# A change to a kernel

A Trainium2 kernel in raw Bass. Each change is traced through the code before it is run; then its result is given, and at the end why.

## The inputs

From the reference program:

~~~python
kernel_name = 'mk_macaron_d1_jaxref_r4_24a286'
~~~

The reference program's inputs, by name, type and shape:

~~~text
L0_attn_x: float32 [2, 2048, 256]
L0_attn_Wq: float32 [256, 256]
L0_attn_bq: float32 [256]
L0_attn_Wk: float32 [256, 256]
L0_attn_bk: float32 [256]
L0_attn_Wv: float32 [256, 256]
L0_attn_bv: float32 [256]
L0_attn_Wo: float32 [256, 256]
L0_attn_bo: float32 [256]
L0_ffn_gate_w: float32 [16, 256]
L0_ffn_Wg: float32 [16, 512, 256]
L0_ffn_Wu: float32 [16, 512, 256]
L0_ffn_Wd: float32 [16, 256, 512]
L0_ffn_Ws_g: float32 [512, 256]
L0_ffn_Ws_u: float32 [512, 256]
L0_ffn_Ws_d: float32 [256, 512]
~~~

## The kernel

This version passes the check below. Parts that the changes do not touch are left out, as marked.

~~~python
from contextlib import ExitStack
import numpy as np
B, S, D = 2, 2048, 256
N = B * S
P = 128
NT = N // P
TPB = S // P
NQ = NT // 4
E, F = 16, 512
CAP = S * 2 // E
H, HD = 16, 16
VW = HD + 1
DC = D // P
FC = F // P
# ... lines 15 to 33 left out
class Signal:
# ... lines 35 to 39 left out
    def done(self, ins):
        self.part(ins, self.by)
    def bump(self, eng):
        eng.sem_inc(self.sem, self.by)
        self.total += self.by
    def at(self, n):
        return self.sem, self.base + int(n * self.by)
    def wait(self, eng, n):
        if n > 0:
            eng.wait_ge(*self.at(n))
class Steps:
    def __init__(self, sem, names):
        self.sem, self.names, self.K = sem, names, len(names)
        self.at = {n: k for k, n in enumerate(names)}
# ... lines 54 to 58 left out
    def wait(self, eng, name, i, d=0):
        v = self.value(name, i, d)
        if isinstance(v, int) and v <= 0:
            return
        eng.wait_ge(self.sem, v)
    def done(self, ins, name):
        assert self.names[self.next] == name, (self.names[self.next], name)
        self.next = (self.next + 1) % self.K
        ins.then_inc(self.sem, 1)
    def skip(self, eng, i, names):
        first = self.at[names[0]]
        v = i * self.K + first
        if v > 0:
            eng.wait_ge(self.sem, v)
# ... lines 73 to 75 left out
        eng.sem_inc(self.sem, len(names))
def passes(eng, n, body, tail=1):
    body(0)
    if n > tail + 1:
        with eng.Fori(1, n - tail) as i:
# ... lines 81 to 83 left out
class Program:
# ... lines 85 to 103 left out
        at = self.nc.sbuf_base + -self.nc.sbuf_base % 32
# ... lines 105 to 108 left out
    def settle(self, eng):
        eng.sem_inc(self.settled, 1)
# ... lines 111 to 121 left out
    def load_stack(self, eng, dst, a, b, head, sem):
        tab, ds = self.head_rows(a, b), self.bass.ds
        for lo, n in ((0, 2 * HD), (2 * HD, HD)) if a == 0 else ((0, HD), (HD, 2 * HD)):
            eng.dma_start(dst[lo:lo + n, :].bitcast(self.f32), tab[0:n, ds(head - b * H, 1), :]).then_inc(sem, 16)
# ... lines 126 to 129 left out
    def load_constants(self, st):
# ... lines 131 to 158 left out
        with self.scope() as t, nc.Block() as blk:
# ... lines 160 to 175 left out
            def _(dve):
# ... lines 177 to 191 left out
                dve.tensor_tensor(self.gate[:, :, at + E:at + 2 * E], gate[:, :, :], self.gate[:, :, at:at + E].bitcast(self.f32),
                                  ALU.subtract).then_inc(s_cast, 1)
                dve.wait_ge(s_cast, 3)
    def ffn(self, x, out, first=0, ready=0, lead=False):
        nc, ALU, ACT, AX, bass = self.nc, self.ALU, self.ACT, self.AX, self.bass
        f32, f32r, bf16 = self.f32, self.f32r, self.bf16
        J, NI, W = NQ, NQ + E, 4 * P
        KN = 6
        with self.scope() as t, nc.Block() as blk:
            KB = 1024
# ... lines 202 to 205 left out
            raw = [t.sb("raw_g", [P, DC, F]), t.sb("raw_u", [P, DC, F])]
            columns_at = [region(f"columns{h}", 32 * KB) for h in range(2)]
            raw.append(t.sb("raw_d", [P, FC, D]))
            assert nc.sbuf_base == base + XQ_AT
            hidden_at = region("hidden", 32 * KB)
            weights_at.append(region("weights1", 24 * KB))
            XT = [columns_at[h]("XT", [P, J, DC, W], f32r) for h in range(2)]
            wts = [weights_at[k]("wts", [P, 6, DC * F], f32r) for k in range(2)]
            xn_all = weights_at[0]("xn", [P, KN, 4, D], f32)
            hT = [hidden_at(f"hT{h}", [P, 2, FC, W], f32r, 16 * KB * h) for h in range(2)]
            xq_all = hidden_at("xq", [P, J, 4, D], f32)
            gl, hf = t.sb("gl", [P, 2, W]), t.sb("hf", [P, 2, W])
            eo = t.sb("eo", [P, 2, 4, D])
            xr = t.sb("xr", [P, 2, 4, ROW])
            wt = t.sb("wt", [P, 2, 4])
            scores = t.sb("scores", [P, 4, B, 4, E])
            rows = t.sb("rows", [P, 4, P])
            idx = t.sb("idx", [P, E, B, CAP // P], self.i32)
            st6, mv = t.sb("st6", [P, 2, 4, 6]), t.sb("mv", [P, 2, 4, 2])
            std, rstd, shift = (t.sb(n_, [P, 2, 4]) for n_ in ("std", "rstd", "shift"))
            mx = t.sb("mx", [P, NT])
            cand, either, drop = (t.sb(n_, [P, 1], self.i32) for n_ in ("cand", "either", "drop"))
            ge, cnt = t.sb("ge", [P, 4 * P], bf16), t.sb("cnt", [P, 1])
            pGU = t.ps("pGU", [P, 4, W])
            pD = t.ps("pD", [P, 2, 2, D])
            pX, pC = t.ps("pX", [P, W]), t.ps("pC", [P, W])
            spare = xr[:, :, :, :].rearrange("p k q w -> p k (q w)")
            lg, dif, ex = (spare[:, k, o:o + NT * E].rearrange("p (t e) -> p t e", e=E)
                           for k, o in ((0, 0), (0, NT * E), (1, 0)))
            lgT = spare[:, 1, NT * E:NT * E + W]
            pL = lambda b: pD[:, b, :, :].rearrange("p r d -> p (r d)")
            by_tile = lambda b: (pX, pC)[b][:, :].rearrange("p (t h e) -> p t e h", h=2, e=E)
            pT = lambda q, c: pGU[:, 2 * (q % 2) + c, :]
            pG, pU = (lambda b: pGU[:, b, :]), (lambda b: pGU[:, 2 + b, :])
            turned = lambda c: (pX, pC)[c][:, :]
            held = lambda q: self.acc[:, 4 * (q % 4):4 * (q % 4) + 4, :]
            ring = lambda q: (q - (ready > 0)) % KN
            kept = [sum(ring(q) == k for q in range(ready, J)) for k in range(KN)]
            def xq(q):
                return held(q) if ready else (self.first_x if q < first else xq_all)[:, q, :, :]
            def xn(q):
                if q < ready:
                    return self.xn_ahead[:, q, :, :] if q < AHEAD else held(q)
                return xn_all[:, ring(q), :, :]
            def weight(k, w, h):
                return wts[k][:, 2 * w + h, :].rearrange("p (c f) -> p c f", c=FC if w == 2 else DC)
            slot = lambda s: 1 if s < J else s % 2
            column = lambda s: s if s < J else s % 2
            sig = self.counter
            s_x = [sig(f"x{q}", 16) for q in range(J)]
            s_raw = [sig(f"raw{w}", 16) for w in range(3)]
            s_stored = [sig(f"stored{k}", 16) for k in range(KN)]
            s_scores = sig("scores_stored", 16 * 4 * B)
            s_res = [sig(f"res{k}", 16) for k in range(2)]
            s_so = [sig(f"shared_out{k}", 16) for k in range(2)]
            s_rows = [sig(f"gathered{k}", 64) for k in range(2)]
            s_sc = [sig(f"scattered{k}", 64) for k in range(2)]
            s_lg, s_lgT = sig("pe_lg"), sig("act_lgT")
            s_LT, s_L, s_turned, s_T, s_G, s_U, s_D, s_tot, s_rpe = (sig("pe_" + n_) for n_ in
                ("LT", "L", "rows", "T", "G", "U", "D", "tot", "route"))
            s_std, s_xn, s_xh, s_ex, s_gelu, s_hh, s_wh = (sig("act_" + n_) for n_ in
                ("std", "xn", "xh", "ex", "gelu", "hh", "wh"))
# ... lines 268 to 274 stand in the diff
            search = {at: n for n, at in enumerate(hooks[:NBITS])}
            TE = TPB * E
            G = P // WQ
            NG = E // G
            FAR, ROUND = 4096.0, float(3 << 22)
            diag = t.sb("diag", [P, B * E])
            thr, need = t.sb("thr", [P, B, E]), t.sb("need", [P, B, E])
            gt, eq, sel = (t.sb(n_, [P, B, TPB, E], bf16) for n_ in ("gt", "eq", "sel"))
            TG = 4
            NTG = TPB // TG
            in_group = t.sb("in_group", [P, B, NTG, E], bf16)
            hi, lo = t.sb("hi", [P, B * TE], bf16), t.sb("lo", [P, B * TE], bf16)
            own = t.sb("own", [P, B, NG, WQ, G])
            found = t.sb("found", [P, B, NG, 2, G])
            best = t.sb("best", [P, 1], self.i32)
            rank, quot = spare[:, 0, 0:B * TE], spare[:, 0, B * TE:2 * B * TE]
            fits = spare[:, 1, 0:B * TE].rearrange("p (b t e) -> p b t e", b=B, e=E)
            mine = spare[:, 1, B * TE:2 * B * TE].rearrange("p (c w g) -> p c w g", w=8, g=G)
            hot_hi = columns_at[0]("hot_hi", [P, TPB * NG, WQ, G], self.f16)
            hot_lo = columns_at[0]("hot_lo", [P, WQ, TE], self.f16, 8 * KB)
            tok = columns_at[1]("tok", [P, WQ, TE], self.f16)
            flat = lambda a_: a_[:, :, :, :].rearrange("p b t e -> p (b t e)")
            by_expert = pC[:, 0:B * E].rearrange("p (b e) -> p b e", e=E)
            p_rank = pC[:, :].rearrange("p (b t e) -> p b t e", b=B, e=E)
            p_tok = pC[:, 0:NG * WQ * G].rearrange("p (n w) -> p n w", n=NG)
            linked = [0]
            by_four = lambda a_: a_.rearrange("p (j t) e -> p j t e", t=4)
            def link(v, m):
                linked[0] += 1
                s_v.done(m)
                s_v.wait(v, linked[0])
            def grouped(v, mask):
                with nc.allow_low_precision(reason="counts up to four"):
                    link(v, v.tensor_reduce(in_group[:, :, :, :].rearrange("p b g e -> p (b g) e"),
                                            mask[:, :, :, :].rearrange("p b (g r) e -> p (b g) e r", r=TG), AX.X, ALU.add))
            def thresholds(v):
                s_go.done(v.tensor_scalar(diag[:, :], self.pick, best[:, :].bitcast(f32), None, ALU.mult))
            def masks(v):
                v.wait_ge(*s_rpe.at(1))
                link(v, v.tensor_copy(thr[:, :, :], by_expert))
                for b in range(B):
                    tb = thr[:, b, :].unsqueeze(1).unsqueeze(1).to_broadcast([P, 4, 4, E])
                    v.tensor_tensor(by_four(gt[:, b, :, :]), scores[:, :, b, :, :], tb, ALU.is_gt)
                    m = v.tensor_tensor(by_four(eq[:, b, :, :]), scores[:, :, b, :, :], tb, ALU.is_equal)
                link(v, m)
                s_go.bump(v)
                grouped(v, eq)
            def needed(v):
                v.wait_ge(*s_rpe.at(2))
                s_go.done(v.tensor_scalar(need[:, :, :], by_expert, -1.0, float(CAP), ALU.mult, ALU.add))
            def select(v):
                v.wait_ge(*s_rpe.at(3))
                for b in range(B):
                    nb = need[:, b, :].unsqueeze(1).to_broadcast([P, TPB, E])
                    m = v.tensor_tensor(fits[:, b, :, :], p_rank[:, b, :, :], nb, ALU.is_le)
                link(v, m)
                link(v, v.tensor_tensor(flat(fits), flat(fits), flat(eq), ALU.mult))
                link(v, v.tensor_tensor(flat(sel), flat(fits), flat(gt), ALU.add))
                grouped(v, sel)
                s_go.bump(v)
            def slots(v):
# ... lines 336 to 339 left out
            def digits(v):
                link(v, v.tensor_scalar(quot, quot, ROUND, None, ALU.add))
                link(v, v.tensor_scalar(quot, quot, ROUND, None, ALU.subtract))
# ... lines 343 to 425 left out
            def split_lo(eng, k, w, by):
                by.done(eng.tensor_tensor(weight(k, w, 1), raw[w][:, :, :], weight(k, w, 0).bitcast(f32), ALU.subtract))
            @blk.sync
            def _(sp):
# ... lines 430 to 448 left out
                for w in range(3):
                    s_wls.wait(sp, w + 1)
# ... lines 451 to 474 left out
                    s_so[k].wait(sp, J // 2 + 1)
            @blk.tensor
            def _(t_):
                def turn_x(q):
                    if q >= ready:
                        t_.wait_ge(*s_xn.at(q - ready + 1))
                    elif q < AHEAD:
                        t_.wait_ge(*self.s_ahead.at(q + 1))
                    else:
                        t_.wait_ge(*self.s_norm.at(q + 1))
                    s_xh.wait(t_, 2 * (q - 1))
                    s_xl.wait(t_, 2 * (q - 1))
                    for j in range(4):
                        for c in range(DC):
                            m = t_.transpose(pT(q, c)[:, j * P:(j + 1) * P], xn(q)[:, j, c * P:(c + 1) * P], self.ident[:, :])
                    s_LT.done(m)
                def logits(q):
                    t_.wait_ge(*s_xl.at(2 * (q + 1)))
                    b, r = q // 4, q % 4
                    for c in range(DC):
                        for h in range(2):
                            m = t_.matmul(pL(b), self.gate[:, c, (3 - r) * 2 * E:(3 - r) * 2 * E + P], XT[h][:, q, c, :],
                                          start=(r, c, h) == (0, 0, 0), stop=(r, c, h) == (3, DC - 1, 1))
                    s_L.done(m)
                def turn_logits(b):
                    t_.wait_ge(*s_lgT.at(b + 1))
                    for j in range(4):
                        m = t_.transpose((pX, pC)[b][:, j * P:(j + 1) * P], lgT[:, j * P:(j + 1) * P], self.ident[:, :])
                    s_lg.done(m)
                def side(s, h):
                    if h == "l":
                        turn_logits(1)
                    if (s, h) in search:
                        s_cnt.wait(t_, search[s, h] + 1)
                        s_tot.done(t_.matmul(pC[:, 0:1], self.same_expert[:, :], cnt[:, :], start=True, stop=True))
                    for step in route_pe.get((s, h), []):
                        step(t_)
                def gu(s, f, hook={}):
                    i = s - 1
                    n, k, col = 4 * i + f, slot(i), column(i)
                    if f == 0:
                        s_xl.wait(t_, 2 * max(i + 1, J))
                        if i < J:
                            t_.wait_ge(*s_wls.at(2))
                        else:
                            s_wl.wait(t_, 3 * (i - J) + 2)
                    for w, (ps, user, by) in enumerate(((pG, s_gelu, s_G), (pU, s_mul, s_U))):
                        user.wait(t_, n - 1)
                        for c in range(DC):
                            cols = slice(f * P, (f + 1) * P)
                            m = self.product3(t_, ps(f % 2), weight(k, w, 0)[:, c, cols], weight(k, w, 1)[:, c, cols],
                                              XT[0][:, col, c, :], XT[1][:, col, c, :], c == 0, c == DC - 1)
                            if c == DC - 1:
                                by.done(m)
                            if (w, c) in hook:
                                side(s, hook[w, c])
                def rows_down(d, q, c, to):
                    k = slot(d)
                    rows_ = slice(q * P, (q + 1) * P)
                    return self.product3(t_, to, hT[0][:, d % 2, c, rows_], hT[1][:, d % 2, c, rows_],
                                         weight(k, 2, 0)[:, c, :], weight(k, 2, 1)[:, c, :], c == 0, c == FC - 1)
# ... lines 536 to 542 stand in the diff
                            s_wl.wait(t_, 3 * (d - J) + 3)
                        if d == 0:
                            t_.wait_ge(*s_soft.at(B))
                    s_ev.wait(t_, 2 * (d - 1) + h + 1)
                    for q in (2 * h, 2 * h + 1):
                        for c in range(FC):
                            m = rows_down(d, q, c, pD[:, q // 2, q % 2, :])
                            if (q, c) == (2 * h + 1, FC - 1):
                                s_D.done(m)
# ... lines 552 to 564 stand in the diff
                        s_Dq.done(m)
                def turn(item, c):
                    if c == 0:
                        s_rows[item % 2].wait(t_, (item - J) // 2 + 1)
                    if item > J:
                        s_xl.wait(t_, 2 * (item - 1) + c + 1)
                    for q in range(4):
                        m = t_.transpose(turned(c)[:, q * P:(q + 1) * P], xr[:, item % 2, q, c * P:(c + 1) * P], self.ident[:, :])
                    s_T.done(m)
                for q in range(J + 2):
                    if q < J:
                        turn_x(q)
                    if q >= 2:
                        logits(q - 2)
                    if q == J - 1:
                        turn_logits(0)
                for s in range(1, J + 1):
                    gu(s, 0, {(0, 1): "a"} if s > 1 else {(0, 0): "l"})
                    gu(s, 1, {(0, 1): "b"} if s > 1 else {})
                    if s == 1:
                        t_.wait_ge(*s_soft.at(B))
                        for j in range(4):
                            m = t_.transpose(pX[:, j * P:(j + 1) * P], scores[:, j, :, :, :].rearrange("p b t e -> p (b t e)"),
                                             self.ident[:, :])
                        s_turned.done(m)
                    if 1 < s < J:
                        down(s, 0, {(0, 1): "c", (1, 3): "d"})
                        down(s, 1, {(3, 2): "e"})
                    gu(s, 2, {(1, 0): "f"} if s > 1 else {(0, 1): "c"})
                    gu(s, 3, {(0, 1): "g"} if s > 1 else {(0, 0): "f", (1, 1): "g"})
                down(J, 0, {(0, 1): "c", (1, 3): "d"})
                down(J, 1, {(3, 2): "e"})
                down(J + 1, 0)
                down(J + 1, 1)
                turn(J, 0)
                turn(J, 1)
                for s in range(J + 1, NI + 2):
                    if s <= NI:
                        gu(s, 0)
                        gu(s, 1)
                    if s < NI:
                        turn(s, 0)
                        turn(s, 1)
                    if s > NI:
                        last_down(NI - 1)
                    elif s > J + 1:
                        down(s, 0)
                        down(s, 1)
                    if s <= NI:
                        gu(s, 2)
                        gu(s, 3)
                if lead:
                    for _ in range(WARM):
                        t_.matmul(pG(0)[:, 0:P], self.ones[:, :], self.ones[:, :],
                                  start=True, stop=True)
            @blk.scalar
            def _(a):
                def deviation(q):
                    n = q - ready
                    a.wait_ge(*s_mv.at(n + 1))
                    s_rstd.wait(a, n - 1)
# ... lines 626 to 655 left out
                def hidden(s, f):
# ... lines 657 to 664 left out
                    s_hh.done(a.activation(hT[0][:, i % 2, f, :], hf[:, f % 2, :], ACT.Copy))
# ... lines 666 to 731 left out
            def _(v):
# ... lines 733 to 737 left out
                    for j in range(4):
                        m = v.bn_stats(st6[:, n % 2, j, :], xq(q)[:, j, :])
                    s_st6.done(m)
                    v.wait_ge(*s_st6.at(n + 1))
                    s_std.wait(v, n - 1)
                    s_shift.wait(v, n - 1)
                    self.settle(v)
                    for j in range(4):
                        m = v.bn_aggr(mv[:, n % 2, j, :], st6[:, n % 2, j, :])
                    s_mv.done(m)
                def scale(q):
                    n = q - ready
                    v.wait_ge(*s_std.at(n + 1))
                    s_xn.wait(v, n - 1)
                    s_rstd.done(v.reciprocal(rstd[:, n % 2, :], std[:, n % 2, :]))
                    v.wait_ge(*s_rstd.at(n + 1))
                    s_shift.done(v.scalar_tensor_tensor(shift[:, n % 2, :], mv[:, n % 2, :, 0], -1.0, rstd[:, n % 2, :],
                                                        ALU.mult, ALU.mult))
                def low_columns(q):
                    for c in range(DC):
                        v.wait_ge(*s_xh.at(2 * q + c + 1))
                        s_xl.done(v.tensor_tensor(XT[1][:, q, c, :], pT(q, c), XT[0][:, q, c, :].bitcast(f32), ALU.subtract))
                def softmax_in(b):
                    ts = slice(b * TPB, (b + 1) * TPB)
                    v.wait_ge(*s_lg.at(b + 1))
                    link(v, v.tensor_reduce(lg[:, ts, :], by_tile(b), AX.X, ALU.add))
                    link(v, v.tensor_reduce(mx[:, ts], lg[:, ts, :], AX.X, ALU.max))
                    s_dif.done(v.tensor_tensor(dif[:, ts, :], lg[:, ts, :], mx[:, ts].unsqueeze(2).to_broadcast([P, TPB, E]),
                                               ALU.subtract))
                def softmax_out(b):
                    ts = slice(b * TPB, (b + 1) * TPB)
                    v.wait_ge(*s_ex.at(b + 1))
                    v.wait_ge(*s_dif.at(b + 1))
                    link(v, v.tensor_reduce(mx[:, ts], ex[:, ts, :], AX.X, ALU.add))
                    link(v, v.reciprocal(mx[:, ts], mx[:, ts]))
                    total = mx[:, ts].rearrange("p (t j) -> p j t", j=4).unsqueeze(3).to_broadcast([P, 4, 4, E])
                    s_soft.done(v.tensor_tensor(scores[:, :, b, :, :], ex[:, ts, :].rearrange("p (t j) e -> p j t e", j=4), total, ALU.mult))
                def decide(n):
                    v.wait_ge(*s_tot.at(n + 1))
                    link(v, v.scalar_tensor_tensor(drop[:, :], pC[:, 0:1], float(CAP), self.powers[:, n:n + 1], ALU.is_lt, ALU.mult))
                    if n == NBITS - 1:
                        link(v, v.tensor_tensor(best[:, :], cand[:, :], drop[:, :], ALU.bitwise_xor))
                    else:
                        link(v, v.tensor_tensor(cand[:, :], either[:, :], drop[:, :], ALU.bitwise_xor))
                def side(s, h):
                    n = search.get((s, h))
                    if n is not None:
                        if n == 0:
                            link(v, v.tensor_copy(cand[:, :], self.bits[:, 0:1]))
                        else:
                            decide(n - 1)
                        s_cnt.done(v.tensor_scalar(ge[:, :], rows[:, :, :].rearrange("p j k -> p (j k)"), cand[:, :].bitcast(f32),
                                                   None, ALU.is_ge, ALU.add, accum_out=cnt[:, :]))
                        if n + 1 < NBITS:
                            link(v, v.tensor_tensor(either[:, :], cand[:, :], self.bits[:, n + 1:n + 2], ALU.bitwise_or))
                    elif hooks.index((s, h)) == NBITS if (s, h) in hooks else False:
                        decide(NBITS - 1)
                    for step in route_dve.get((s, h), []):
                        step(v)
                def mul(s, f):
                    n = 4 * (s - 1) + f
# ... lines 799 to 805 stand in the diff
                    v.wait_ge(*s_hh.at(4 * i + f + 1))
                    s_hl.done(v.tensor_tensor(hT[1][:, i % 2, f, :], hf[:, f % 2, :], hT[0][:, i % 2, f, :].bitcast(f32), ALU.subtract))
                def gathered(item):
                    for c in range(DC):
                        v.wait_ge(*s_xh.at(2 * item + c + 1))
                        s_xl.done(v.tensor_tensor(XT[1][:, column(item), c, :], turned(c),
                                                  XT[0][:, column(item), c, :].bitcast(f32), ALU.subtract))
                def evacuate(s, h):
                    d = s - 2
                    k = d % 2
                    if h == 0:
                        if d < J:
                            v.wait_ge(*s_res[k].at(d // 2 + 1))
                        else:
                            s_so[k].wait(v, J // 2)
                            s_sc[k].wait(v, (d - J) // 2)
                            s_wt.wait(v, d - J + 1)
                    v.wait_ge(*s_D.at(2 * d + h + 1))
                    for r in range(2):
                        q = 2 * h + r
                        if d < J:
                            m = v.scalar_tensor_tensor(eo[:, k, q, :], pD[:, h, r, :], 0.5, eo[:, k, q, :], ALU.mult, ALU.add)
                        else:
                            m = v.tensor_scalar(eo[:, k, q, :], pD[:, h, r, :], wt[:, k, q:q + 1], 0.5, ALU.mult, ALU.mult)
                    s_ev.done(m)
                def evacuate_last(d):
                    k = d % 2
                    s_sc[k].wait(v, (d - J) // 2)
                    s_wt.wait(v, d - J + 1)
                    for q in range(4):
                        v.wait_ge(*s_Dq.at(q + 1))
                        s_evq.done(v.tensor_scalar(eo[:, k, q, :], own_bank(q), wt[:, k, q:q + 1], 0.5,
                                                   ALU.mult, ALU.mult))
                def gate_weights(item):
                    s_ev.wait(v, 2 * (item - 1))
                    col = xr[:, item % 2, :, :].rearrange("p q w -> p w q")[:, D + item - J:D + item - J + 1, :]
                    s_wt.done(v.tensor_copy(wt[:, item % 2, :].unsqueeze(1), col))
                def split(item, w):
                    s_wh.wait(v, 3 * (item - J + 1) + w + 1)
                    split_lo(v, slot(item), w, s_wl)
                if ready:
                    statistics(ready)
                    statistics(ready + 1)
                    scale(ready)
                    low_columns(0)
                    scale(ready + 1)
                    statistics(ready + 2)
                    low_columns(1)
                    scale(ready + 2)
                    for q in range(2, J):
                        low_columns(q)
                    softmax_in(0)
                    for k in range(4):
                        self.s_out[k].wait(v, 2)
                    v.wait_ge(*self.s_table.at(READY))
                else:
                    for q in range(J + 3):
                        if q < J:
                            statistics(q)
                        if q >= 3:
                            low_columns(q - 3)
                        if q < J:
                            scale(q)
                        if q == J + 1:
                            softmax_in(0)
                softmax_out(0)
                softmax_in(1)
                softmax_out(1)
                for s in range(1, J + 1):
                    side(s, "b")
                    mul(s, 0)
                    if s == 1:
                        v.wait_ge(*s_turned.at(1))
                        s_rowed.done(v.tensor_copy(rows[:, :, :], pX[:, :].rearrange("p (j k) -> p j k", k=P)))
                        v.wait_ge(*s_rowed.at(1))
# ... lines 881 to 888 stand in the diff
                    if s > 1:
                        evacuate(s, 0)
                    side(s, "f")
                    if s > 1:
                        evacuate(s, 1)
                    side(s, "g")
# ... lines 895 to 902 stand in the diff
                low(J, 2)
                side(J, "f")
                mul(J, 3)
                side(J + 1, "a")
                low(J, 3)
                evacuate(J, 0)
                evacuate(J, 1)
                evacuate(J + 1, 0)
                gathered(J)
                evacuate(J + 1, 1)
                gate_weights(J)
                for s in range(J + 1, NI + 2):
                    if s < NI:
                        split(s, 0)
                    if s <= NI:
                        mul(s, 0)
                        mul(s, 1)
                        low(s, 0)
                        low(s, 1)
                    if s < NI:
                        gathered(s)
                        split(s, 1)
                    if s > NI:
                        evacuate_last(NI - 1)
                    elif s > J + 1:
                        evacuate(s, 0)
                        evacuate(s, 1)
                    if s < NI:
                        gate_weights(s)
                        split(s, 2)
                    if s <= NI:
                        mul(s, 2)
                        mul(s, 3)
                        low(s, 2)
                        low(s, 3)
                if lead:
                    self.counter("proj_w", 16).wait(v, 2)
                    s_wh.wait(v, 3 * (E + 1) + 1)
                    s_wl.done(v.tensor_tensor(self.lead_w[1][:, :, :], self.qkv_raw[:, :, :], self.lead_w[0][:, :, :].bitcast(f32),
                                              ALU.subtract))
                    self.counter("proj_x_lead0", 16).wait(v, 1)
                    s_mv.wait(v, J)
                    for j in range(4):
                        m = v.bn_stats(st6[:, J % 2, j, :], self.lead_x[0][:, j, :])
                    s_st6.done(m)
                    s_st6.wait(v, J + 1)
                    s_std.wait(v, J)
                    self.settle(v)
                    for j in range(4):
                        m = v.bn_aggr(mv[:, J % 2, j, :], st6[:, J % 2, j, :])
                    s_mv.done(m)
                    s_std.wait(v, J + 1)
                    s_rstd.done(v.reciprocal(self.lead[:, 0, :], std[:, J % 2, :]))
                    s_rstd.wait(v, J + 1)
                    s_shift.done(v.scalar_tensor_tensor(self.lead[:, 1, :], mv[:, J % 2, :, 0], -1.0, self.lead[:, 0, :],
                                                        ALU.mult, ALU.mult))
                    s_shift.wait(v, J + 1)
            @blk.gpsimd
            def _(g):
                def gather(item):
                    k, e = item % 2, item - J
                    if e >= 2:
                        s_T.wait(g, 2 * (e - 1))
                        s_wt.wait(g, e - 1)
                    self.settle(g)
                    rows_ = idx[:, e, :, :].rearrange("p b h -> p (b h)")
                    for q in range(4):
                        s_rows[k].part(g.indirect_dma_start(xr[:, k, q, :], None, self.table[:, :],
                                                            bass.IndirectOffsetOnAxis(rows_[:, q:q + 1], 0)), 16)
                def scatter(item):
                    k, e = item % 2, item - J
                    if e == 0:
                        for n_ in range(2):
                            s_so[n_].wait(g, J // 2)
                    else:
                        s_sc[1 - k].wait(g, (e - 1) // 2 + 1)
                    rows_ = idx[:, e, :, :].rearrange("p b h -> p (b h)")
                    for q in range(4):
                        if item == NI - 1:
                            g.wait_ge(*s_evq.at(q + 1))
                            self.settle(g)
                        elif q % 2 == 0:
                            g.wait_ge(*s_ev.at(2 * item + q // 2 + 1))
                            self.settle(g)
                        sent = g.indirect_dma_start(out, bass.IndirectOffsetOnAxis(rows_[:, q:q + 1], 0), eo[:, k, q, :],
                                                    None, compute_op=ALU.add)
                        if item == NI - 1 and q < 2:
                            s_so[q].done(sent)
                        else:
                            s_sc[k].part(sent, 16)
                def split_shared(w):
                    if ready:
                        s_raw[w].wait(g, 1)
                        s_wh.done(g.tensor_copy(weight(1, w, 0), raw[w][:, :, :]))
                    s_wh.wait(g, w + 1)
                    n = weight(1, w, 0).shape[1] // 2
                    for half in range(2):
                        part = slice(half * n, (half + 1) * n)
                        m = g.tensor_tensor(weight(1, w, 1)[:, part, :], raw[w][:, part, :], weight(1, w, 0)[:, part, :].bitcast(f32),
                                            ALU.subtract)
                    s_wls.done(m)
                for q in range(ready, J):
                    if ready:
                        split_shared(q - ready)
                    g.wait_ge(*s_xn.at(q - ready + 1))
                    if not ready and q >= KN:
                        s_stored[q % KN].wait(g, 1)
                    s_stored[ring(q)].done(g.dma_start(tv[q], xn(q)))
                    if not ready and 3 <= q <= 5:
# ... lines 1012 to 1019 stand in the diff
                        g.wait_ge(*s_scores.at(1))
                        for k in range(KN):
                            s_stored[k].wait(g, kept[k])
                        gather(J)
                        gather(J + 1)
                for s in range(J + 1, NI + 2):
                    if J + 1 < s + 1 < NI and s > J:
                        gather(s + 1)
                    if s > J + 1:
                        scatter(s - 2)
        for made in self.signals.values():
            made.base = made.total
    def projections(self, st, x):
        nc, ALU, ACT, bass, AX = self.nc, self.ALU, self.ACT, self.bass, self.AX
        f32, f32r, bf16, sig = self.f32, self.f32r, self.bf16, self.counter
        J, W, KS = NQ, 4 * P, ROWS_RING
        with self.scope() as t, nc.Block() as blk:
            w = self.lead_w
            trig = t.sb("trig", [P, 2, S])
            bias = t.sb("bias", [P, 4])
            head_of = t.sb("head_of", [P, 32], bf16)
            xq_ring = t.sb("xq", [P, 2, 4, D])
            xq = lambda q: xq_ring[:, q % 3 - 1, :, :] if q > 1 and q % 3 else self.lead_x[q % 3][:, :, :]
            xn = t.sb("xn", [P, 2, 4, D])
            st6, mv = t.sb("st6", [P, 2, 4, 6]), t.sb("mv", [P, 2, 4, 2])
            std, rstd, shift = (t.sb(n_, [P, 2, 4]) for n_ in ("std", "rstd", "shift"))
            rstd_of = lambda q: rstd[:, q % 2, :] if q else self.lead[:, 0, :]
            shift_of = lambda q: shift[:, q % 2, :] if q else self.lead[:, 1, :]
            xT = [self.sk_at(f"xT{h}", [P, 2, DC, W], f32r, (16 + 8 * h) * 1024) for h in range(2)]
            turn_pair = t.sb("turn_pair", [P, 2, 4, W])
            turn_last = t.sb("turns", [P, 4, W])
            turns = [turn_pair[:, 0, :, :], turn_pair[:, 1, :, :], turn_last[:, :, :]]
            both = self.rows_at("halves", [P, KS, 2, 2, W], f32r)
            half = [both[:, :, h, :, :] for h in range(2)]
            squares = t.sb("squares", [P, 6, W], bf16)
            norm, top = t.sb("norm", [P, J // 2]), t.sb("top", [P, 1])
            best, prod = t.sb("best", [1, 2]), t.sb("prod", [1, 1])
            zero, warm = self.sq_at("zero", [B * H, 512], f32), t.sb("warm", [1, 1])
            pX = t.ps("pX", [P, DC, W])
            pQ = t.ps("pQ", [P, 3, W])
            pV = t.ps("pV", [P, 2, 2, D])
            pN = t.ps("pN", [P, W])
            s_x = [sig(f"proj_x{k}", 16) for k in range(3)]
            s_x1 = sig("proj_x_lead1", 16)
            s_c, s_zero = sig("proj_const", 16), sig("proj_zero", 16)
            s_n0 = sig("proj_act_first")
            s_trig = [sig("proj_trig_first", 16), sig("proj_trig", 16)]
            s_T, s_Q, s_V, s_N, s_tt = (sig("proj_pe_" + n_) for n_ in ("T", "Q", "V", "N", "top"))
            s_std, s_xn, s_xh, s_sq, s_hi, s_ve = (sig("proj_act_" + n_) for n_ in ("std", "xn", "xh", "sq", "hi", "v"))
            s_set, s_st6, s_mv, s_rstd, s_shift, s_xl, s_turn, s_norm, s_top, s_flag = (
                sig("proj_dve_" + n_) for n_ in ("set", "stats", "mv", "rstd", "shift", "xl", "turn", "norm", "top", "flag"))
            s_y, s_lo = (sig("proj_pool_" + n_) for n_ in ("y", "lo"))
            s_last, s_last_y = sig("proj_dve_lo"), sig("proj_dve_y")
            POOL_LOW = 2 * J - 3
            HEAD_AFTER = ((4, 0), (4, 1), (5, 0), (5, 1))
            s_clear = self.s_clear
            xv = x.rearrange("(q t p) d -> q p t d", t=4, p=P)
            @blk.sync
            def _(sp):
                def load(q):
                    s_xn.wait(sp, q - 2)
                    s_x[q % 3].done(sp.dma_start(xq(q), xv[q]))
                def store(n):
# ... lines 1083 to 1239 left out
            def _(v):
# ... lines 1241 to 1263 left out
                def low_columns(q):
                    for c in range(DC):
                        v.wait_ge(*s_xh.at(2 * q + c + 1))
                        s_xl.done(v.tensor_tensor(xT[1][:, q % 2, c, :], pX[:, c, :], xT[0][:, q % 2, c, :].bitcast(f32), ALU.subtract))
# ... lines 1268 to 1301 left out
                def low(n):
                    v.wait_ge(*s_hi.at(n + 1))
                    s_last.done(v.tensor_tensor(half[1][:, n % KS, :, :], turns[n % 3][:, 0:2, :],
                                                half[0][:, n % KS, :, :].bitcast(f32), ALU.subtract))
                k = (2 * J - 1) % 3
                s_turn.wait(v, 4 * J)
                v.tensor_tensor(turns[k][:, 0, :], turns[k][:, 0, :], turns[k][:, 2, :], ALU.subtract)
                s_last_y.done(v.tensor_tensor(turns[k][:, 1, :], turns[k][:, 1, :], turns[k][:, 3, :], ALU.add))
                low(POOL_LOW)
# ... lines 1311 to 1313 left out
                low(POOL_LOW + 1)
# ... lines 1315 to 1320 left out
                low(POOL_LOW + 2)
                v.wait_ge(*s_flag.at(3))
            @blk.gpsimd
            def _(g):
# ... lines 1325 to 1330 left out
                def turned(n):
                    k = n % 3
                    g.wait_ge(*s_turn.at(2 * (n + 1)))
                    g.tensor_tensor(turns[k][:, 0, :], turns[k][:, 0, :], turns[k][:, 2, :], ALU.subtract)
                    s_y.done(g.tensor_tensor(turns[k][:, 1, :], turns[k][:, 1, :], turns[k][:, 3, :], ALU.add))
                def low(n):
                    g.wait_ge(*s_hi.at(n + 1))
                    s_lo.done(g.tensor_tensor(half[1][:, n % KS, :, :], turns[n % 3][:, 0:2, :],
                                              half[0][:, n % KS, :, :].bitcast(f32), ALU.subtract))
                for n in range(2 * J - 1):
                    turned(n)
                    if 1 <= n <= POOL_LOW:
                        low(n - 1)
# ... lines 1344 to 1347 left out
    def exact_shift(self):
# ... lines 1349 to 1351 left out
        with self.scope() as t, nc.Block() as blk:
# ... lines 1353 to 1366 left out
            def guarded(eng, body):
                r = eng.value_load(self.unsafe[0:1, 0:1], min_val=0, max_val=1)
                with eng.If(r > 0):
                    body(eng)
                eng.end_ifs()
            def heads(eng, body):
                for b in range(B):
                    with eng.Fori(b * H, (b + 1) * H) as h:
# ... lines 1375 to 1404 left out
            def _(v):
                def run(v):
                    v.tensor_copy(ident[:, :], self.ident[:, :]).then_inc(s_ident, 1)
                    v.sem_inc(s_go, 1)
                    def head(b, h):
# ... lines 1410 to 1422 left out
                        dve_h.done(v.scalar_tensor_tensor(halves[:, 1, :], pM[:, 0:P], -1.0,
                                                          halves[:, 0, :].bitcast(self.f32), ALU.mult, ALU.subtract), "lo")
# ... lines 1425 to 1459 left out
        at = 64 * (hh % 2) + 3 * HD
# ... lines 1461 to 1463 left out
    def attention(self, x, out):
        nc, ALU, ACT, bass = self.nc, self.ALU, self.ACT, self.bass
        f32, f32r, sig = self.f32, self.f32r, self.counter
# ... lines 1467 to 1472 left out
        with self.scope() as t, nc.Block() as blk:
# ... lines 1474 to 1766 left out
            def _(v):
# ... lines 1768 to 1787 left out
                def split(m, c, part=slice(0, 512), again=0):
# ... lines 1789 to 1798 left out
                    s_yT.done(v.scalar_tensor_tensor(yT[1][:, part], yq[:, part], bias_v[:, c:c + 1], yT[0][:, part].bitcast(f32),
                                                     ALU.add, ALU.subtract))
# ... lines 1801 to 1841 left out
                for n in range(NW):
# ... lines 1843 to 1848 left out
                    if n == 60:
# ... lines 1850 to 1852 left out
                        s_wh.done(v.tensor_tensor(wo[1][:, :, :], raw[:, :, :], wo[0][:, :, :].bitcast(f32), ALU.subtract))
# ... lines 1854 to 1874 left out
        sig = self.counter
# ... lines 1876 to 1943 left out
~~~

## The check

Each version is built for the chip and then run in the instruction-level simulator with its race detector on. The run must end, and the outputs must be finite and agree with the reference within bounds. A version can fail by a data race, a semaphore race, a deadlock, NaN or inf, wrong values, a read of memory that it has not written, or a refusal by the build. The simulator fills memory that was never written with NaN and refuses most reads of bytes that still belong to an earlier tile. The race detector takes semaphore waits and drains, with what follows from them, as order. Queue order serves between TensorE's matmuls and transposes, except in the row-tile case below; on another engine it does not order a compute instruction's write after an earlier compute instruction's read, whatever the distance. It also counts as data races, when nothing orders them, two engines on one PSUM bank and 32-partition quadrant, reads included; two matmuls from different row tiles of one tiling mode into one bank and quadrant; and two Pool instructions in which different Q7 cores both read or both write the same 16 partitions, the cores being counted from each operand's start partition. A wait on an engine's compute instruction covers its earlier compute instructions. Most reads of SBUF or PSUM bytes last written under another tensor's name are refused, padding included.

## Change 1, to the kernel above

~~~diff
--- before.py
+++ after.py
@@ -268,7 +268,13 @@
             s_st6, s_mv, s_rstd, s_shift, s_xl, s_soft, s_rowed, s_mul, s_hl, s_ev, s_wl, s_wt, s_dif, s_cnt, s_v, s_go, s_hot, s_idx = (
                 sig("dve_" + n_) for n_ in ("stats", "mv", "rstd", "shift", "xl", "soft", "rows", "mul", "hl", "ev", "wl", "wt",
                                             "dif", "cnt", "route", "go", "hot", "idx"))
-            s_wls = sig("pool_wl")
+            s_wls, s_hlp = sig("pool_wl"), sig("pool_hl")
+            POOL_LOWS = 4 * (J - 1) + 2
+            def low_made(eng, n):
+                if n <= POOL_LOWS:
+                    s_hlp.wait(eng, n)
+                else:
+                    s_hl.wait(eng, n - POOL_LOWS)
             s_Dq, s_evq = sig("pe_last_D"), sig("dve_last_ev")
             own_bank = lambda q: (pD[:, 0, 0, :], pX[:, 0:D], pD[:, 1, 0, :], pC[:, 0:D])[q]
             hooks = [(1, h) for h in "cfg"] + [(s, h) for s in range(2, J + 1) for h in "abcdefg"]
@@ -536,7 +542,7 @@
                 def down(s, h, hook={}):
                     d = s - 2
                     if h == 0:
-                        t_.wait_ge(*s_hl.at(4 * (d + 1)))
+                        low_made(t_, 4 * (d + 1))
                         if d < J:
                             t_.wait_ge(*s_wls.at(3))
                         else:
@@ -552,13 +558,13 @@
                             if (q, c) in hook:
                                 side(s, hook[q, c])
                 def last_down(d):
-                    t_.wait_ge(*s_hl.at(4 * d + FC - 1))
+                    low_made(t_, 4 * d + FC - 1)
                     s_wl.wait(t_, 3 * (d - J) + 3)
                     s_ev.wait(t_, 2 * d)
                     for q in range(2):
                         for c in range(FC - 1):
                             rows_down(d, q, c, own_bank(q))
-                    t_.wait_ge(*s_hl.at(4 * (d + 1)))
+                    low_made(t_, 4 * (d + 1))
                     for q in range(4):
                         for c in range(FC - 1 if q < 2 else 0, FC):
                             m = rows_down(d, q, c, own_bank(q))
@@ -799,7 +805,7 @@
                     v.wait_ge(*s_gelu.at(n + 1))
                     v.wait_ge(*s_U.at(n + 1))
                     s_hh.wait(v, n - 1)
-                    s_hl.wait(v, n - 1)
+                    low_made(v, n - 1)
                     s_mul.done(v.tensor_tensor(hf[:, f % 2, :], gl[:, f % 2, :], pU(f % 2), ALU.mult))
                 def low(s, f):
                     i = s - 1
@@ -881,8 +887,6 @@
                     side(s, "c")
                     mul(s, 1)
                     side(s, "d")
-                    low(s, 0)
-                    low(s, 1)
                     side(s, "e")
                     if s == J:
                         break
@@ -895,8 +899,6 @@
                     mul(s, 2)
                     side(s + 1, "a")
                     mul(s, 3)
-                    low(s, 2)
-                    low(s, 3)
                     if s <= 3:
                         split(J, s - 1)
                 mul(J, 2)
@@ -1012,8 +1014,17 @@
                         split_shared(q - 3)
                 if ready:
                     g.wait_ge(*self.s_table.at(READY))
+                def low(n):
+                    s, f = n // 4 + 1, n % 4
+                    g.wait_ge(*s_hh.at(n + 1))
+                    s_hlp.done(g.tensor_tensor(hT[1][:, (s - 1) % 2, f, :], hf[:, f % 2, :],
+                                               hT[0][:, (s - 1) % 2, f, :].bitcast(f32), ALU.subtract))
+                for n in range(6):
+                    low(n)
                 for d in range(J):
-                    g.wait_ge(*s_ev.at(2 * (d + 1)))
+                    if d < J - 2:
+                        for n in range(4 * d + 6, 4 * d + 10):
+                            low(n)
                     s_so[d % 2].done(g.dma_start(ov[d], eo[:, d % 2, :, :]))
                     if d == J - 3:
                         g.wait_ge(*s_idx.at(1))
~~~

### Trace

1. The diff, hunk by hunk, with J = NQ = 8 and FC = 4.
- Hunk 1 adds the counter `s_hlp`, the constant `POOL_LOWS` = 4·7 + 2 = 30, and `low_made`, which waits on `s_hlp` for n ≤ 30 and on `s_hl` at n − 30 above that.
- Hunk 2 routes the TensorE wait in `down` through `low_made`; it guards reads of `hT[1]`.
- Hunk 3 does the same for both waits in `last_down`.
- Hunk 4 does the same for the VectorE wait in `mul`, which guards the rewrite of `hf`.
- Hunks 5 and 6 remove `low(s, 0..3)` from the VectorE loop over s = 1..J.
- Hunk 7 adds a GpSimd `low(n)` that reads `hf` and `hT[0]`, writes `hT[1]` and increments `s_hlp`. It also removes `g.wait_ge(*s_ev.at(2 * (d + 1)))` in front of the store of `eo[:, d % 2]` to `ov[d]`.

2. Do the counts agree with `POOL_LOWS`? GpSimd issues n = 0..5, then for d = 0..5 the ranges 6..9, 10..13, up to 26..29. That is 30 instructions, n = 0..29, and `s_hlp` ends at 30. VectorE keeps `low(J, 2)` and `low(J, 3)`, which are n = 30 and 31, and then every low for s > J. After n = 30 `s_hl` is 1, which is count 31 − 30. The mapping holds.

3. Does a wait on `s_hl` alone leave a GpSimd low uncovered? `down(9, 0)` has d = 7 and waits for count 32, that is `s_hl` ≥ 2. It reads `hT[1][:, 1, 0..3]`, where f = 0 and 1 come from GpSimd lows 28 and 29. Earlier on TensorE, `down(8, 0)` waited only for `s_hlp` ≥ 28. On VectorE, `mul(8, 2)` has n = 30 and waits for `s_hlp` ≥ 29, and `mul(8, 3)` has n = 31 and waits for `s_hlp` ≥ 30. `low(J, 3)` follows `mul(J, 3)` on VectorE, so `s_hl` ≥ 2 implies that all 30 GpSimd lows have finished. The chain through `mul(8, 3)` closes it.

4. Are the operands legal on GpSimd? `hf` comes from `t.sb`, and `hT` from `hidden_at`, a region among the SBUF allocations; none is a `t.ps` tile, so the PSUM ban is met. All three cover 128 partitions from partition 0, so each Q7 core touches its own 16 partitions in every instruction. The output is f32r from a compute instruction with f32 inputs, the form that `split_shared` builds on `weight(1, w, 1)`. The Trainium skill does not say more on f32r outputs from GpSimd.

5. Are the inputs of the GpSimd low written first? `g.wait_ge(*s_hh.at(n + 1))` covers the ScalarE copy that writes `hT[0][:, i % 2, f]` from `hf[:, f % 2]`. That copy follows `mul(n)`; the wait inside `hidden` is left out and unchanged by the diff. The next write of that `hf` slot is `mul` at n + 2, which waits for count n + 1, the completion of low n. Both directions are ordered.

6. Does the GpSimd write of `hT[1]` overtake TensorE reads of item i − 2? The VectorE `low` carried only the `s_hh` wait, and the GpSimd one carries the same. `hh(n)` follows `mul(n)`, which waits on `s_U` at n + 1. For f = 2 and 3, `gu(s, 2)` stands after `down(s, 1)`, and for f = 0 and 1 `gu(s, 0)` stands after `down(s - 1, 1)`. The slot of item i = s − 1 was last read by `down(s - 1, ·)` with d = s − 3, which precedes `gu(s, 0)` on TensorE, and a wait on a later matmul covers earlier ones. For s = 8 the reader is `down(7, ·)`, issued in the loop at s = 7. The `s_U` wait closes it.

7. What now orders the store of `eo` after its evacuation? `evacuate(s, h)` with d = s − 2 writes `eo[:, d % 2, 2h..2h+1]` and increments `s_ev`; the removed line waited for both halves. The remaining GpSimd waits before store d are those of the lows.
- d = 0: the last low is n = 9, waiting for `s_hh` ≥ 10, so it follows `mul(3, 1)`. `evacuate(2, 0)` and `evacuate(2, 1)` are in trip s = 2 on VectorE, ahead of `mul(3, 1)`. Following `s_mul` for n = 9 covers these earlier VectorE instructions.
- d = 3: the last low is n = 21, which is `mul(6, 1)`; the evacuations are in trip s = 5. Covered.
- d = 5: the last low is n = 29, which is `mul(8, 1)`; the evacuations are in trip s = 7. Covered.
- d = 6 and d = 7: `d < J - 2` is false, so no low and no wait stands before `g.dma_start(ov[d], eo[:, d % 2, :, :])`.

8. Does an earlier GpSimd wait cover d = 6 and d = 7? At `d == J - 3` = 5, after the store, GpSimd waits on `s_idx` ≥ 1, `s_scores` and `s_stored`, then runs `gather(J)` and `gather(J + 1)`, where e is 0 and 1 and the `e >= 2` waits are skipped. `s_idx` is a VectorE counter whose increment is left out. On VectorE the loop breaks at s = J before its evacuations; `evacuate(J, 0)`, `evacuate(J, 1)` and `evacuate(J + 1, ·)` come after `side(J + 1, "a")` and `low(J, 3)`, and the printed `side` calls that run `route_dve` steps all stand before them. `evacuate(J + 1, 1)` even follows `gathered(J)`, which depends on the turn of rows that `gather(J)` fetches, and that gather follows the `s_idx` wait. So `s_idx` ≥ 1 cannot cover `evacuate(9, 1)`.

9. Following it to the failure. Store d = 7 reads `eo[:, 1]`, and `evacuate(9, 1)` writes `eo[:, 1, 2..3]`. `settle` shows only a `sem_inc`, not a wait, so it does not order the store after that evacuation. In the other direction, `evacuate` for d < J waits on `s_res[k]` and `s_D`, not on `s_so`. The loader behind `s_res` is left out; an order through it would have to put the load for d = 7 after store d = 5, not after store d = 7, since the passing code stores d = 7 after the evacuation. The DMA read and the VectorE write are therefore unordered. Store d = 6 against `evacuate(8, ·)` on `eo[:, 0]` has the same gap and comes first. The Trainium skill, "DMA: Bandwidth & Descriptors", states that DMA engines do not wait on semaphores and that any wait happens on the issuing sequencer, so nothing later holds the transfer back.

10. Can the run stop earlier in a deadlock? `mul(n)` needs low n − 2, which needs `hh(n - 2)`, which needs `mul(n - 2)`; the chain points backwards. `down(2, 0)` needs `s_hlp` ≥ 4, lows 0..3 of step 1. GpSimd reaches the lows after its q loop, which depends on `s_xn` and `s_wh`, and `gu(1, 0)` needed `s_wls` from that loop already. `evacuate` for d + 2 needs `s_res`, at most store d, issued after low 4d + 9; that low needs `mul(d + 3, 1)`, which precedes `evacuate(d + 4, 0)` on VectorE. The `s_idx` wait comes after low 29, so `mul(8, 3)` is not blocked by it. No cycle forms on the printed lines.

11. Weighing. The moved lows are counted correctly and ordered on both sides, and the stores for d = 0..5 stay covered through `s_hh`. The stores for d = 6 and 7 lost their only wait on `s_ev`, and the missing order exists on every schedule. Wrong rows in the output would follow, but the race detector meets the unordered accesses to `eo` first. The forecast is a data race on `eo` between the GpSimd-issued store and the VectorE evacuation.

Verdict before the run: it fails with a data race (chance of passing: 3 in 100).

### Result

The version failed with a data race.

~~~text
RaceCondition: Single-core race (core 0)
READ(114_eo) without proper synchronization with prior op WRITE(114_eo) that updates 49_res0 to 64, but this READ only waited on 49_res0 >= 48. Both are SDMA packets (numbered per (queue, engine) ring, over the whole run, in the order their producers registered them): prior is packets on HWDGE queue of SP (qSPDynamicHW) engines 0,1,2,3,4,5,6,7,8,9,10,11,12,13,14,15 (#36 on engine 0); current is packets on SWDGE queue 0 (qPoolDynamic) engines 0,1,2,3,4,5,6,7,8,9,10,11,12,13,14,15 (#22 on engine 0): different DMA queues, and nothing but a waited semaphore orders packets across queues. Remedy: wa [cut]
Prior Instruction I-181 :  SP DMACopy wait:S[49_shared_out0]>=48 out=[dt.float32@114_eo_set:[[2048, 128], [256, 4], [1, 256]]] in=[dt.float32@x_set+786432:[[256, 128], [32768, 4], [1, 256]]] queue=qSPDynamicHW mode=Copy oob_is_err=True cce_op=AluOpType.bypass single_packet=False ant_dge_precooked=True  update:S[49_res0]+=16
Current Instruction I-6099 :  PL DMACopy out=[dt.float32@x_after_ffn1_set+786432:[[256, 128], [32768, 4], [1, 256]]] in=[dt.float32@114_eo_set:[[2048, 128], [256, 4], [1, 256]]] queue=qPoolDynamic mode=Copy oob_is_err=True cce_op=AluOpType.bypass single_packet=False ant_dge_precooked=False  update:S[49_shared_out0]+=16
~~~

## Trying a fix

Steps 7 to 9 found this fault. Offset 786432 is 6 · 131072, so I-6099 is store d = 6; I-181 fills `114_eo` for it, taking `49_res0` to 64. The deleted `s_ev` wait, which follows `evacuate`'s `s_res` wait, must return.

~~~diff
--- before.py
+++ after.py
@@ -1026,4 +1026,5 @@
                         for n in range(4 * d + 6, 4 * d + 10):
                             low(n)
+                    g.wait_ge(*s_ev.at(2 * (d + 1)))
                     s_so[d % 2].done(g.dma_start(ov[d], eo[:, d % 2, :, :]))
                     if d == J - 3:
~~~

The wait orders every store after both evacuations, and so after the residual load. For d = 0..5 low 4d + 9 already follows them through `mul(d + 3, 1)`, so it adds no cycle. For d = 6, 7 all GpSimd lows are issued, and `gather(J)`, which `evacuate(J + 1, 1)` needs, goes out at d = 5. No count or space changes. The remaining risk is a left-out line that relied on the removed VectorE lows, or on `s_hl`. Chance of passing: 85 in 100.

The patched version passed the check.

The run confirms that the restored `s_ev` wait removes the reported race and brings no deadlock in the simulator; the patched version was not run on a chip. It cures the fault for d = 6 and 7. For d = 0..5 the low 4d + 9 already gives that order, so the wait is redundant there and gives up no overlap. All moved lows stay on GpSimd, and no other printed place needs mending.

## Why change 1 failed

The deciding rule stands in the message: only a waited semaphore orders packets across queues. The Trainium skill, "DMA: Bandwidth & Descriptors", agrees: a DMA reading what an earlier DMA wrote must first wait for its completion.

Before the change, `s_ev` ≥ 14 covered `evacuate(8, 1)` and with it `evacuate(8, 0)`, which waits for `s_res[0].at(4)`. A chip could be harmed too (not run): the store could send `eo` before the load or the evacuation has written it.

The trace in hindsight. Step 7 decided it: no wait that covers the evacuation precedes the store for d = 6 and 7, and step 9 put d = 6 first. Step 11 named another partner, "between the GpSimd-issued store and the VectorE evacuation"; the reported write is the SP load. The evacuation pair lacks the same wait, is not reported, and is closed in the patched version. For `evacuate(9, 1)` step 8 has a printed chain through `gathered(J)`; for d = 6 it rested on the left-out `s_idx` increment, and the message settles that: the read had only waited on `49_res0 >= 48`. Steps 9 and 10 rested on the left-out loader, whose printed wait `shared_out0` ≥ 48 confirms that load 6 follows store 4. Steps 5 to 7 rested on the left-out `hidden` wait; the patched version keeps those lows and passes, which bears out steps 5 and 6 for the simulator.

To carry over. When a wait in front of a DMA store is removed because moved instructions now wait on that queue, check every trip, above all the last ones where a condition skips those instructions. List every writer of the stored buffer that the removed wait covered by chain, an earlier DMA load included.
